# A change to a kernel

A Trainium2 kernel in raw Bass. Each change is traced through the code before it is run; then its result is given, and at the end why.

## The inputs

From the reference program:

~~~python
kernel_name = 'mk_cond_seq_d2_seqx_r4_7568c9'
~~~

The reference program's inputs, by name, type and shape:

~~~text
x: float32 [128, 64, 256]
cond_1024: float32 [128, 256]
L0_cond_mat_qkv_w: float32 [768, 256]
L0_cond_q_bias: float32 [256]
L0_cond_v_bias: float32 [256]
L0_cond_scale_mul: float32 [1, 16, 1, 1]
L0_cond_proj_w: float32 [256, 256]
L0_cond_proj_b: float32 [256]
L0_cond_ada_w: float32 [1536, 256]
L0_cond_ada_b: float32 [1536]
L0_cond_fc1_w: float32 [1024, 256]
L0_cond_fc1_b: float32 [1024]
L0_cond_fc2_w: float32 [256, 1024]
L0_cond_fc2_b: float32 [256]
L1_cond_norm_g: float32 [256]
L1_cond_norm_b: float32 [256]
L1_cond_Wq: float32 [256, 256]
L1_cond_bq: float32 [256]
L1_cond_Wk: float32 [256, 256]
L1_cond_bk: float32 [256]
L1_cond_Wv: float32 [256, 256]
L1_cond_bv: float32 [256]
L1_cond_emb_W: float32 [256, 512]
L1_cond_emb_b: float32 [512]
L1_cond_sn_g: float32 [256]
L1_cond_sn_b: float32 [256]
L1_cond_out_W: float32 [256, 256]
L1_cond_out_b: float32 [256]
~~~

## The kernel

This version passes the check below. Parts that the changes do not touch are left out, as marked.

~~~python
import math
from contextlib import ExitStack
import numpy as np
import concourse.bass as bass
from concourse import mybir
ALU = mybir.AluOpType
ACT = mybir.ActivationFunctionType
F32 = mybir.dt.float32
BF16 = mybir.dt.bfloat16
X_AXIS = mybir.AxisListType.X
P = 128
B, L, C = 128, 64, 256
H = 16
HD = C // H
D_FF = 1024
NC_ = C // P
SEQ = P // L
TILES = B // SEQ
UNROLL = 4
GROUPS = TILES // UNROLL
HPC = P // HD
G_ = HPC // 2
HI, LO = 0, 1
X_PARTS = (0, 1, 4, GROUPS)
LOG_100 = math.log(100.0)
LN2 = math.log(2.0)
class Tile:
    def __init__(self, j, u, unroll=UNROLL):
        self.j, self.u = j + u // unroll, u % unroll
        self.n = self.j * unroll + self.u
    def slot(self, slots):
        return self.u % slots
    def since(self, slots, each=1):
        if isinstance(self.n, int) and self.n < slots:
            return None
        return (self.n + 1 - slots) * each
    def rows(self, x):
        return x[:, bass.ds(self.j, 1), self.u]
def pipeline(eng, stages, tiles=TILES, unroll=UNROLL, reach=4):
    deepest = max(lag for lag, _ in stages)
    ahead = min(lag for lag, _ in stages)
    first = -(-(deepest + reach) // unroll)
    last = tiles // unroll + ahead // unroll
    def step(j, u, known):
        for lag, stage in stages:
            if known and not 0 <= unroll * j + u - lag < tiles:
                continue
            stage(Tile(j, u - lag, unroll))
    for s in range(unroll * (ahead // unroll), unroll * first):
        step(0, s, True)
    with eng.Fori(first, last) as j:
        for u in range(unroll):
            step(j, u, False)
    for s in range(unroll * last, tiles + deepest):
        step(0, s, True)
def condition_kernel(nc, x, cond, qkv_w, q_bias, v_bias, scale_mul, proj_w, proj_b, ada_w, ada_b,
                     fc1_w, fc1_b, fc2_w, fc2_b, norm_g, norm_b, wq, bq, wk, bk, wv, bv,
                     emb_w, emb_b, sn_g, sn_b, out_w, out_b, out):
    with ExitStack() as ctx:
        m = Shared(nc, ctx)
        setup(nc, m, x, cond, qkv_w, q_bias, v_bias, scale_mul, proj_w, proj_b, ada_w, ada_b,
              fc1_w, fc1_b, fc2_w, fc2_b, norm_g, norm_b, wq, bq, wk, bk, wv, bv,
              emb_w, emb_b, sn_g, sn_b, out_w, out_b)
        attention_pass(nc, m, x)
        feed_forward_pass(nc, m, fc2_w)
        linear_pass(nc, m, cond, out)
class Shared:
    def __init__(self, nc, ctx):
        def sb(name, shape, dt):
            return ctx.enter_context(nc.sbuf_tensor(name, shape, dt))
        self.x_all = sb("x_all", [P, GROUPS, UNROLL, C], F32)
        self.ident = sb("ident", [P, P], F32)
        self.minus_half = sb("minus_half", [P, UNROLL], F32)
        self.eps_norm3 = sb("eps_norm3", [P, 1], F32)
        self.eps_ln = sb("eps_ln", [P, 1], F32)
        self.scale1, self.shift1, self.scale2, self.shift2, self.scale3, self.shift3 = (
            sb(n, [P, NC_, B], F32) for n in ("scale1", "shift1", "scale2", "shift2", "scale3", "shift3"))
        self.gammas = nc.dram_tensor("gammas", [B, 2 * C], F32, kind="Internal").ap()
        self.w_qkv = sb("w_qkv", [P, NC_, 3 * C], F32)
        self.w_proj = sb("w_proj", [P, NC_, C], F32)
        self.w_fc1 = sb("w_fc1", [P, 2, NC_, D_FF], BF16)
        self.w_fc2 = sb("w_fc2", [P, 2, D_FF // P, C], BF16)
        self.w_qv3 = sb("w_qv3", [P, NC_, 2 * C], F32)
        self.w_k3 = sb("w_k3", [P, NC_, C], F32)
        self.w_out3 = sb("w_out3", [P, NC_, C], F32)
        self.fc1_full = sb("fc1_full", [P, NC_, D_FF], F32)
        self.x_here = [ctx.enter_context(nc.semaphore(f"x_here{i}")) for i in range(3)]
        self.ff_here = ctx.enter_context(nc.semaphore("ff_here"))
        self.linear_here = ctx.enter_context(nc.semaphore("linear_here"))
        self.b_qkv = sb("b_qkv", [P, 3 * C], F32)
        self.b_proj = sb("b_proj", [P, C], F32)
        self.b_fc2 = sb("b_fc2", [P, C], F32)
        self.b_qv3 = sb("b_qv3", [P, 2 * C], F32)
        self.b_out3 = sb("b_out3", [P, C], F32)
        self.b_fc1 = sb("b_fc1", [P, D_FF // P], F32)
        self.b_k3 = sb("b_k3", [P, NC_], F32)
        self.g_norm3 = sb("g_norm3", [P, NC_], F32)
        self.b_norm3 = sb("b_norm3", [P, NC_], F32)
        self.norm_weight = sb("norm_weight", [P, 2 * H], F32)
        self.log_256 = sb("log_256", [P, 1], F32)
        self.minus_shift = sb("minus_shift", [P, 1], F32)
        self.same_head = sb("same_head", [P, P], F32)
def setup(nc, m, x, cond, qkv_w, q_bias, v_bias, scale_mul, proj_w, proj_b, ada_w, ada_b,
          fc1_w, fc1_b, fc2_w, fc2_b, norm_g, norm_b, wq, bq, wk, bk, wv, bv,
          emb_w, emb_b, sn_g, sn_b, out_w, out_b):
    chunked = "(c p) n -> p c n"
    with ExitStack() as ctx:
        def sb(name, shape, dt=F32):
            return ctx.enter_context(nc.sbuf_tensor(name, shape, dt))
        def sem(name):
            return ctx.enter_context(nc.semaphore(name))
        cond_sb = sb("cond_sb", [P, C])
        cond_act = sb("cond_act", [P, C])
        cond_t = sb("cond_t", [P, NC_, B])
        w_ada = sb("w_ada", [P, NC_, 6 * C])
        w_emb = sb("w_emb", [P, NC_, 2 * C])
        b_ada_row = sb("b_ada_row", [P, 2 * C])
        b_ada = sb("b_ada", [P, 6 * NC_])
# ... lines 119 to 128 left out
        ps = [ctx.enter_context(nc.psum_tensor(f"set_ps{i}", [P, 512], F32)) for i in range(6)]
        cond_here = sem("cond_here")
        heads_here = sem("heads_here")
        ada_here = sem("ada_here")
        emb_here = sem("emb_here")
        attention_here = sem("attention_here")
        silu_done = sem("silu_done")
        exp_done = sem("exp_done")
# ... lines 137 to 144 left out
        gammas_stored = sem("gammas_stored")
        block = ctx.enter_context(nc.Block())
        def row(a):
            return a[None, :].to_broadcast([P, a.shape[0]])
        def column(a):
            return a.rearrange("(k p) -> p k", p=P)
        def load(eng, loads, signal):
            for to, source in loads:
                eng.dma_start(to, source, allow_slow_non_contiguous=True).then_inc(signal, 16)
        @block.sync
        def _(sp):
            load(sp, [(cond_sb[:], cond)], cond_here)
            load(sp, [(w_ada[:], ada_w.rearrange(chunked, p=P))], ada_here)
            load(sp, [(m.x_all[:, X_PARTS[0]:X_PARTS[1]], x_tiles(x)[:, X_PARTS[0]:X_PARTS[1]])], m.x_here[0])
            load(sp, [(m.w_qkv[:], qkv_w.rearrange(chunked, p=P))], attention_here)
            load(sp, [(w_emb[:], emb_w.rearrange(chunked, p=P))], emb_here)
            load(sp, [(m.w_proj[:], proj_w.rearrange(chunked, p=P))], attention_here)
            sp.wait_ge(gammas_made, 1)
            sp.dma_start(m.gammas, gamma_rows[:]).then_inc(gammas_stored, 16)
            sp.wait_ge(gammas_stored, 16)
            sp.wait_ge(attention_here, 16 * 5)
        @block.scalar
        def _(act):
            load(act, [(head_scale[:], scale_mul.rearrange("a h b c -> (a b c) h").to_broadcast([P, H]))], heads_here)
            load(act, [(b_ada_row[:], row(ada_b[0:2 * C])), (b_ada[:], column(ada_b))], ada_here)
            load(act, [(b_emb[:], column(emb_b)), (g_sn[:], column(sn_g)), (b_sn[:], column(sn_b))], emb_here)
            load(act, [(m.b_qkv[:, 0:C], row(q_bias)), (m.b_qkv[:, 2 * C:3 * C], row(v_bias)), (m.b_proj[:], row(proj_b))],
                 attention_here)
            act.wait_ge(cond_here, 16)
            act.activation(cond_act[:], cond_sb[:], ACT.Silu).then_inc(silu_done, 1)
            load(act, [(m.b_fc1[:], column(fc1_b)), (m.b_fc2[:], row(fc2_b))], m.ff_here)
            load(act, [(m.b_qv3[:, 0:C], row(bq)), (m.b_qv3[:, C:2 * C], row(bv)), (m.b_out3[:], row(out_b)),
                       (m.b_k3[:], column(bk)), (m.g_norm3[:], column(norm_g)), (m.b_norm3[:], column(norm_b))],
                 m.linear_here)
            act.wait_ge(heads_made, 1)
            act.activation(head_exp[:], head_scale[:], ACT.Exp).then_inc(exp_done, 1)
            act.wait_ge(consts_made, 8)
            act.activation(m.norm_weight[:, 0:H], head_scale[:], ACT.Exp, scale=-2.0)
            act.wait_ge(emb_here, 16 * 4)
            for i in (1, 2):
                part = slice(X_PARTS[i], X_PARTS[i + 1])
                load(act, [(m.x_all[:, part], x_tiles(x)[:, part])], m.x_here[i])
            load(act, [(m.fc1_full[:], fc1_w.rearrange(chunked, p=P))], m.ff_here)
            load(act, [(m.w_qv3[:, :, 0:C], wq.rearrange(chunked, p=P)), (m.w_qv3[:, :, C:2 * C], wv.rearrange(chunked, p=P)),
                      (m.w_k3[:], wk.rearrange(chunked, p=P)), (m.w_out3[:], out_w.rearrange(chunked, p=P))],
                 m.linear_here)
        @block.gpsimd
        def _(pool):
            pool.memset(m.ident[:], 0.0).then_inc(consts_made, 1)
            pool.memset(m.minus_half[:], -0.5).then_inc(consts_made, 1)
            pool.memset(m.b_qkv[:, C:2 * C], 0.0).then_inc(consts_made, 1)
            pool.memset(m.log_256[:], 8 * LN2).then_inc(consts_made, 1)
            pool.memset(m.norm_weight[:], 1.0).then_inc(consts_made, 1)
            pool.memset(m.eps_norm3[:], 1e-5).then_inc(consts_made, 1)
            pool.memset(m.eps_ln[:], 1e-6).then_inc(consts_made, 1)
            pool.memset(m.same_head[:], 1.0).then_inc(consts_made, 1)
            pool.wait_ge(consts_made, 8)
            pool.affine_select(out=m.ident[:], in_=m.ident[:], compare_op=ALU.not_equal, fill=1.0, base=0,
                               pattern=[[-1, P]], channel_multiplier=1).then_inc(consts_made, 1)
            pool.affine_select(out=band[:].rearrange("p (h e) -> p h e", e=HD),
                               in_=m.same_head[:].rearrange("p (h e) -> p h e", e=HD), compare_op=ALU.is_ge, fill=0.0,
                               base=0, pattern=[[-HD, HPC], [0, HD]], channel_multiplier=1).then_inc(consts_made, 1)
            pool.wait_ge(consts_made, 10)
            pool.affine_select(out=m.same_head[:].rearrange("p (h e) -> p h e", e=HD),
                               in_=band[:].rearrange("p (h e) -> p h e", e=HD), compare_op=ALU.is_ge, fill=0.0,
                               base=HD - 1, pattern=[[HD, HPC], [0, HD]], channel_multiplier=-1).then_inc(consts_made, 1)
            pool.wait_ge(consts_made, 11)
        @block.tensor
        def _(pe):
            pe.wait_ge(consts_made, 9)
            pe.wait_ge(silu_done, 1)
            for c in range(NC_):
                last = pe.transpose(ps[0][:, c * P:(c + 1) * P], cond_act[:, c * P:(c + 1) * P], m.ident[:])
            last.then_inc(transposed, 1)
            pe.wait_ge(cond_t_made, 1)
            pe.wait_ge(ada_here, 16 * 3)
            for c in range(NC_):
                last = pe.matmul(ps[1][:, :], cond_t[:, c, :], w_ada[:, c, 0:2 * C], start=(c == 0), stop=(c == NC_ - 1))
            last.then_inc(products, 1)
            for k in range(8):
                for c in range(NC_):
                    last = pe.matmul(ps[2 + k // 4][:, (k % 4) * B:(k % 4 + 1) * B],
                                     w_ada[:, c, 2 * C + k * P:2 * C + (k + 1) * P], cond_t[:, c, :],
                                     start=(c == 0), stop=(c == NC_ - 1))
            last.then_inc(products, 1)
            pe.wait_ge(emb_here, 16 * 4)
            for k in range(4):
                for c in range(NC_):
                    last = pe.matmul(ps[4][:, k * B:(k + 1) * B], w_emb[:, c, k * P:(k + 1) * P], cond_t[:, c, :],
                                     start=(c == 0), stop=(c == NC_ - 1))
            last.then_inc(products, 1)
        @block.vector
        def _(dve):
            dve.wait_ge(heads_here, 16)
            dve.tensor_scalar(head_scale[:], head_scale[:], LOG_100, None, ALU.min).then_inc(heads_made, 1)
            dve.wait_ge(heads_made, 1)
            dve.wait_ge(exp_done, 1)
            dve.tensor_reduce(top[:], head_exp[:], X_AXIS, ALU.max).then_inc(heads_made, 1)
            dve.wait_ge(heads_made, 2)
            dve.tensor_scalar(top[:], top[:], -80.0, 0.0, ALU.add, ALU.max).then_inc(heads_made, 1)
            dve.wait_ge(heads_made, 3)
            dve.tensor_scalar(m.minus_shift[:], top[:], -1.0, None, ALU.mult)
            dve.wait_ge(transposed, 1)
            dve.tensor_copy(cond_t[:], ps[0][:, 0:NC_ * B].rearrange("p (c b) -> p c b", c=NC_)).then_inc(cond_t_made, 1)
            dve.wait_ge(ada_here, 16 * 3)
            dve.wait_ge(products, 1)
            dve.tensor_tensor(gamma_rows[:], ps[1][:], b_ada_row[:], ALU.add).then_inc(gammas_made, 1)
            dve.wait_ge(products, 2)
            for k, (to, one) in enumerate(((m.scale1, 1.0), (m.scale2, 1.0), (m.shift1, 0.0), (m.shift2, 0.0))):
                for c in range(NC_):
                    i = k * NC_ + c
                    dve.tensor_scalar(to[:, c, :], ps[2 + i // 4][:, (i % 4) * B:(i % 4 + 1) * B],
                                      b_ada[:, 2 * NC_ + i:2 * NC_ + i + 1], one, ALU.add, ALU.add)
            dve.wait_ge(emb_here, 16 * 4)
            dve.tensor_scalar(b_sn_half[:], b_sn[:], 0.5, None, ALU.mult).then_inc(b_halved, 1)
            dve.wait_ge(products, 3)
            for c in range(NC_):
                dve.tensor_scalar(scale_plus[:, c, :], ps[4][:, c * B:(c + 1) * B], b_emb[:, c:c + 1], 1.0,
                                  ALU.add, ALU.add).then_inc(modulations, 1)
                dve.tensor_scalar(m.shift3[:, c, :], ps[4][:, (NC_ + c) * B:(NC_ + c + 1) * B],
                                  b_emb[:, NC_ + c:NC_ + c + 1], 0.5, ALU.add, ALU.mult).then_inc(modulations, 1)
            dve.wait_ge(modulations, 4)
            dve.wait_ge(b_halved, 1)
            for c in range(NC_):
                dve.tensor_scalar(m.scale3[:, c, :], scale_plus[:, c, :], g_sn[:, c:c + 1], 0.5, ALU.mult, ALU.mult)
                dve.scalar_tensor_tensor(m.shift3[:, c, :], scale_plus[:, c, :], b_sn_half[:, c:c + 1], m.shift3[:, c, :],
                                         ALU.mult, ALU.add)
def x_tiles(x):
    return x.rearrange("(j u s) l c -> (s l) j u c", s=SEQ, u=UNROLL)
def reuse(eng, sem, tile, slots, each=1):
    count = tile.since(slots, each)
    if count is not None:
        eng.wait_ge(sem, count)
def bank_free(eng, sem, tile, offset, each=1):
    n = tile.n + offset
    if isinstance(n, int):
        if n < 0:
            return
        n = min(n, TILES - 1)
    eng.wait_ge(sem, (n + 1) * each)
def attention_pass(nc, m, x):
    PAIRS = H // 2
    VW = HD + 1
    with ExitStack() as ctx:
        def sb(name, shape, dt=F32, slots=2):
            return [ctx.enter_context(nc.sbuf_tensor(f"{name}{i}", shape, dt)) for i in range(slots)]
        def sem(name):
            return ctx.enter_context(nc.semaphore(name))
        stats = sb("stats", [P, 6])
        mean_var = sb("mean_var", [P, 2], F32, 4)
        rstd = sb("rstd", [P, 1], F32, 4)
        x_hat = sb("x_hat", [P, C])
        x1_t = sb("x1_t", [P, NC_, P])
        qk = sb("qk", [P, 2 * C], F32, 4)
        v_full = sb("v_full", [P, C], F32, 4)
        v_split = sb("v_split", [P, 2, PAIRS, 2, HD], BF16)
# ... lines 301 to 315 left out
        ps_x = ctx.enter_context(nc.psum_tensor("ps_x", [P, 512], F32))
        ps_qk = ctx.enter_context(nc.psum_tensor("ps_qk", [P, 512], F32))
        ps_v = ctx.enter_context(nc.psum_tensor("ps_v", [P, 512], F32))
        ps_qkt = ctx.enter_context(nc.psum_tensor("ps_qkt", [P, 512], F32))
        ps_s = ctx.enter_context(nc.psum_tensor("ps_s", [P, SEQ, PAIRS, L], F32))
        ps_o = ctx.enter_context(nc.psum_tensor("ps_o", [P, SEQ, 512], F32))
# ... lines 322 to 367 left out
        block = ctx.enter_context(nc.Block())
        gamma1 = m.gammas.rearrange("(j u s) n -> s j u n", s=SEQ, u=UNROLL)
        @block.sync
        def _(sp):
            def load_gain(t):
                if isinstance(t.n, int):
                    reuse(sp, branch_gained, t, 4)
                for s in range(SEQ):
                    source = gamma1[s:s + 1, bass.ds(t.j, 1), t.u, 0:C]
                    sp.dma_start(gain[t.slot(4)][s * L:(s + 1) * L, :],
                                 source.rearrange("s j n -> (s j) n").to_broadcast([L, C])
                                 ).then_inc(gain_here[t.slot(4)], 16)
            def place_k(t):
                if t.since(2) is None:
                    sp.wait_ge(k_cleared, 2)
                sp.wait_ge(qk_lo_made, t.n + 1)
                a = t.slot(2)
                for g in range(G_):
                    for r in range(2):
                        rows = slice((2 * g + r) * HD, (2 * g + r + 1) * HD)
                        sp.dma_start(
                            k_pairs[a][rows, :, :, :, g, r, :].rearrange("p a c s k -> p (a c s) k"),
                            qk_t[a][rows, 1].rearrange("p a c (s k) -> p (a c s) k", s=SEQ)
                        ).then_inc(k_pairs_here[a], 16)
            pipeline(sp, [(4, place_k), (8, load_gain)])
            sp.wait_ge(x_updated, TILES)
            sp.wait_ge(m.ff_here, 16 * 3)
        @block.gpsimd
        def _(pool):
            for a in range(4):
                pool.memset(v_pairs[a][:], 0.0).then_inc(cleared, 1)
            pool.wait_ge(cleared, 4)
            for a in range(4):
                for r in range(2):
                    pool.memset(v_pairs[a][r * L:(r + 1) * L, :, HI, r, :, HD:VW], 1.0).then_inc(ones_set, 1)
            pool.wait_ge(ones_set, 8)
            def rstd_of(t):
                a = t.slot(2)
                reuse(pool, x_hat_made, t, 4)
                pool.wait_ge(mean_made, t.n + 1)
                pool.tensor_tensor(rstd[t.slot(4)][:], mean_var[t.slot(4)][:, 1:2], m.eps_ln[:], ALU.add).then_inc(var_eps_made, 1)
                pool.wait_ge(var_eps_made, t.n + 1)
                pool.tensor_tensor(rstd[t.slot(4)][:], rstd[t.slot(4)][:], m.minus_half[:, 0:1], ALU.pow).then_inc(rstd_made, 1)
            def normalise(t):
                a = t.slot(2)
                pool.wait_ge(factors_made, t.n + 1)
                reuse(pool, qk_turned, t, 2)
                pool.tensor_tensor(heads(qk_hat[a][:]), heads(qk[t.slot(4)][:]), over_channels(factors[a][:]), ALU.mult
                                   ).then_inc(qk_hat_made, 1)
            def update(t):
                a = t.slot(2)
                pool.wait_ge(branch_made, t.n + 1)
                pool.wait_ge(gain_here[t.slot(4)], (t.j + 1) * 16 * SEQ)
                pool.tensor_tensor(branch[a][:], branch[a][:], gain[t.slot(4)][:], ALU.mult).then_inc(branch_gained, 1)
            def add(t):
                a = t.slot(2)
                pool.wait_ge(branch_gained, t.n + 1)
                pool.tensor_tensor(t.rows(m.x_all), t.rows(m.x_all), branch[a][:, None, :], ALU.add
                                   ).then_inc(x_updated, 1)
            def split_fc1(t):
                if isinstance(t.n, int) and t.n == TILES - 1:
                    pool.wait_ge(fc1_hi_made, 1)
                    pool.tensor_tensor(m.w_fc1[:, LO], m.fc1_full[:], m.w_fc1[:, HI], ALU.subtract)
            def e_lo(t):
                a = t.slot(2)
                pool.wait_ge(exp_made, t.n + 1)
                reuse(pool, pv_done, t, 2)
                pool.tensor_tensor(flat(e_split[a][:, LO]), flat(e_full[a][:]), flat(e_split[a][:, HI]), ALU.subtract
                                   ).then_inc(e_lo_made, 1)
            pipeline(pool, [(4, normalise), (1, rstd_of), (10, update), (10, add), (6, e_lo), (7, split_fc1)])
        @block.scalar
        def _(act):
            def modulate_second(t):
                a = t.slot(2)
                act.wait_ge(x1_made, t.n + 1)
                reuse(act, qkv_done, t, 2)
                for s in range(SEQ):
                    act.activation(x1_t[a][:, 1, s * L:(s + 1) * L], ps_xt[:, P + s * L:P + (s + 1) * L], ACT.Identity,
                                   bias=by_seq(m.shift1, 1, t, s), scale=by_seq(m.scale1, 1, t, s)
                                   ).then_inc(x1_second, 1)
            def square(t):
                a = t.slot(2)
                act.wait_ge(qk_biased, t.n + 1)
                reuse(act, norms_made, t, 2)
                act.activation(squares[a][:], qk[t.slot(4)][:], ACT.Square).then_inc(squared, 1)
            def v_hi(t):
                a = t.slot(2)
                act.wait_ge(v_biased, t.n + 1)
                reuse(act, v_placed, t, 2)
                act.activation(v_split[a][:, HI].rearrange("p k r e -> p (k r e)"), v_full[t.slot(4)][:], ACT.Copy
                               ).then_inc(v_hi_made, 1)
            def logs(t):
                a = t.slot(2)
                act.wait_ge(norms_weighted, t.n + 1)
                reuse(act, factors_made, t, 2)
                act.activation(log_norms[a][:], norms[a][:], ACT.Ln, scale=65536.0).then_inc(logs_made, 1)
            def factor(t):
                a = t.slot(2)
                act.wait_ge(logs_made, t.n + 1)
                reuse(act, qk_hat_made, t, 2)
                act.activation(factors[a][:], log_norms[a][:], ACT.Exp, bias=m.log_256[:], scale=-0.5).then_inc(factors_made, 1)
            def qk_hi(t):
                a = t.slot(2)
                act.wait_ge(qk_turned, t.n + 1)
                reuse(act, scores_done, t, 2)
                act.activation(qk_t[a][:, :, HI].rearrange("p w c k -> p w (c k)"),
                               ps_qkt[:, :].rearrange("p (w k) -> p w k", w=2), ACT.Copy).then_inc(qk_hi_made, 1)
            def split_fc1(t):
                if isinstance(t.n, int) and t.n == TILES - 1:
                    act.wait_ge(m.ff_here, 16 * 3)
                    act.activation(m.w_fc1[:, HI], m.fc1_full[:], ACT.Copy).then_inc(fc1_hi_made, 1)
            def high_exponentials(t):
                a = t.slot(2)
                act.wait_ge(scores_done, t.n + 1)
                reuse(act, pv_done, t, 2)
                act.activation(flat(e_split[a][:, HI]), flat(ps_s[:]), ACT.Exp, bias=m.minus_shift[:])
            def full_exponentials(t):
                a = t.slot(2)
                reuse(act, e_lo_made, t, 2)
                act.activation(flat(e_full[a][:]), flat(ps_s[:]), ACT.Exp, bias=m.minus_shift[:]).then_inc(exp_made, 1)
            def o_copy(t):
                a = t.slot(2)
                act.wait_ge(o_turned, t.n + 1)
                reuse(act, proj_done, t, 2)
                act.activation(o_t[a][:].rearrange("p c k -> p (c k)"), ps_ot, ACT.Copy).then_inc(o_t_made, 1)
            act.preload_act_table_set("natural_log_exp_and_others")
            pipeline(act, [(3, square), (6, high_exponentials), (2, modulate_second), (4, split_fc1), (4, qk_hi),
                           (6, full_exponentials), (3, logs), (3, factor), (4, v_hi), (8, o_copy)])
        @block.tensor
        def _(pe):
# ... lines 498 to 548 left out
            def qkv(t):
# ... lines 550 to 558 left out
                for c in range(NC_):
                    last = pe.matmul(ps_vv, x1_t[a][:, c, :], m.w_qkv[:, c, 2 * C:3 * C], start=(c == 0), stop=(c == NC_ - 1))
                last.then_inc(qkv_done, 1)
            def turn_x(t):
# ... lines 563 to 568 left out
                last.then_inc(x_hat_t, 1)
            pipeline(pe, [(6, scores), (4, turn_qk), (9, project), (7, probs_v), (8, turn_o), (2, qkv), (1, turn_x)])
        @block.vector
        def _(dve):
# ... lines 573 to 580 left out
            def modulate(t):
# ... lines 582 to 584 left out
                for s in range(SEQ):
                    at = slice(s * L, (s + 1) * L)
                    last = dve.tensor_scalar(x1_t[a][:, 0, at], ps_xt[:, at], by_seq(m.scale1, 0, t, s),
                                             by_seq(m.shift1, 0, t, s), ALU.mult, ALU.add)
                last.then_inc(x1_made, 1)
            def residual(t):
                a = t.slot(2)
                dve.wait_ge(proj_done, t.n + 1)
                reuse(dve, x_updated, t, 2)
                dve.tensor_tensor(branch[a][:], ps_y, m.b_proj[:], ALU.add).then_inc(branch_made, 1)
# ... lines 595 to 601 left out
            def place_v(t):
                a = t.slot(2)
                dve.wait_ge(v_lo_made, t.n + 1)
                reuse(dve, pv_done, t, 4)
                if isinstance(t.n, int) and t.n < 4:
                    dve.wait_ge(cleared, 4)
                for s in range(SEQ):
# ... lines 609 to 612 left out
            def outputs(t):
                a = t.slot(2)
                dve.wait_ge(pv_done, t.n + 1)
                dve.reciprocal(inv_sum[a][:], o_blocks[:, :, :, 0, :, HD]).then_inc(sums_inverted, 1)
                dve.wait_ge(sums_inverted, t.n + 1)
                reuse(dve, o_turned, t, 2)
                for g in range(2):
                    for s in range(SEQ):
                        to = o_full[a][s * L:(s + 1) * L, :].rearrange("p (k g r e) -> p k g r e", g=2, r=2, e=HD)[:, :, g]
                        last = dve.tensor_tensor(
                            to, o_blocks[g * L:(g + 1) * L, s, :, g, :, 0:HD],
                            inv_sum[a][g * L:(g + 1) * L, s, :, :, None].to_broadcast([L, PAIRS // 2, 2, HD]), ALU.mult)
                last.then_inc(o_made, 1)
            def statistics(t):
                a = t.slot(2)
                if isinstance(t.n, int) and t.n in (0, UNROLL, 2 * UNROLL):
                    dve.wait_ge(m.x_here[t.n // UNROLL], 16)
                if not isinstance(t.n, int) or t.n:
                    dve.wait_ge(stats_made, t.n)
                reuse(dve, mean_made, t, 2)
                reuse(dve, x_hat_made, t, 4)
                dve.bn_stats(stats[a][:], t.rows(m.x_all).rearrange("p j n -> p (j n)")).then_inc(stats_made, 1)
            def aggregate(t):
                a = t.slot(2)
                if t.n is TILES - 1:
                    dve.wait_ge(stats_made, TILES)
                    dve.wait_ge(x_hat_made, TILES - 4)
                dve.bn_aggr(mean_var[t.slot(4)][:], stats[a][:]).then_inc(mean_made, 1)
            def qk_lo(t):
# ... lines 642 to 646 left out
            def hat(t):
                a = t.slot(2)
                dve.wait_ge(rstd_made, t.n + 1)
                reuse(dve, x_hat_t, t, 2)
                dve.tensor_scalar(x_hat[a][:, None, :], t.rows(m.x_all), mean_var[t.slot(4)][:, 0:1], rstd[t.slot(4)][:],
                                  ALU.subtract, ALU.mult).then_inc(x_hat_made, 1)
            def biases(t):
# ... lines 654 to 660 left out
            for a in range(2):
                dve.memset(k_pairs[a][:], 0.0).then_inc(k_cleared, 1)
            pipeline(dve, [(3, biases), (2, modulate), (8, outputs), (5, place_v), (3, reduce_norms), (4, qk_lo),
                           (1, hat), (9, residual), (-1, statistics), (0, aggregate), (4, v_low)])
def half(t, each):
    return ((t.j * UNROLL + t.u) // 2 + 1) * each if isinstance(t.j, int) else (t.j * (UNROLL // 2) + t.u // 2 + 1) * each
def heads(a):
    return a.rearrange("p (h e) -> p h e", e=HD)
def over_channels(a):
    return a[:, :, None].to_broadcast([a.shape[0], a.shape[1], HD])
def flat(a):
    names = " ".join("abcdef"[:len(a.shape) - 1])
    return a.rearrange(f"p {names} -> p ({names})")
def by_seq(a, c, t, s):
    return a[:, c, :].rearrange("p (j k) -> p j k", k=UNROLL * SEQ)[:, bass.ds(t.j, 1), t.u * SEQ + s]
def feed_forward_pass(nc, m, fc2_w):
    T = UNROLL
    BLOCKS = TILES // T
    SPLITS = ((HI, HI), (HI, LO), (LO, HI))
    F_CHUNKS = D_FF // P
    N = T * P
    with ExitStack() as ctx:
        def sb(name, shape, dt=F32, slots=2):
            return [ctx.enter_context(nc.sbuf_tensor(f"f_{name}{i}", shape, dt)) for i in range(slots)]
        def sem(name):
            return ctx.enter_context(nc.semaphore(f"f_{name}"))
        fc2_full = sb("fc2_full", [P, F_CHUNKS, C], F32, 1)[0]
        stats = sb("stats", [P, T, 6])
        mean_var = sb("mean_var", [P, T, 2])
# ... lines 690 to 697 left out
        ps_t = ctx.enter_context(nc.psum_tensor("f_ps_t", [P, NC_, N], F32))
        ps_h = [ctx.enter_context(nc.psum_tensor(f"f_ps_h{i}", [P, N], F32)) for i in range(4)]
        ps_y = ctx.enter_context(nc.psum_tensor("f_ps_y", [P, T, C], F32))
        gain_here = [sem(f"gain_here{i}") for i in range(2)]
        fc2_here = sem("fc2_here")
        w_hi_made = sem("w_hi_made")
        w_lo_made = sem("w_lo_made")
# ... lines 705 to 721 left out
        x_updated = sem("x_updated")
        block = ctx.enter_context(nc.Block())
        gamma2 = m.gammas.rearrange("(b u s) n -> s b u n", s=SEQ, u=T)
        def rows(t):
            return m.x_all[:, bass.ds(t.n, 1)].rearrange("p b u n -> p (b u) n")
        def by_block(a, t):
            a = a[:].rearrange("p c (b s) -> p c b s", s=T * SEQ)[:, :, bass.ds(t.n, 1), :]
            return a.rearrange("p c b s -> p c (b s)")[:, :, :, None].to_broadcast([P, NC_, T * SEQ, L])
        def run(eng, stages):
            pipeline(eng, stages, BLOCKS, 2, 2)
        @block.sync
        def _(sp):
            sp.dma_start(fc2_full[:], fc2_w.rearrange("(c p) n -> p c n", p=P)).then_inc(fc2_here, 16)
            sp.wait_ge(m.linear_here, 16 * 10)
        @block.gpsimd
        def _(pool):
            def shift(t):
                pool.wait_ge(x_scaled, t.n + 1)
                pool.tensor_tensor(x2[:].rearrange("p c (s l) -> p c s l", l=L),
                                   x2[:].rearrange("p c (s l) -> p c s l", l=L), by_block(m.shift2, t), ALU.add
                                   ).then_inc(x2_made, 1)
            def rstd_of(t):
                a = t.slot(2)
                reuse(pool, x_hat_made, t, 2, T)
                pool.wait_ge(mean_made, (t.n + 1) * T)
                pool.tensor_tensor(rstd[a][:], mean_var[a][:, :, 1], m.eps_ln[:].to_broadcast([P, T]), ALU.add
                                   ).then_inc(var_eps_made, 1)
                pool.wait_ge(var_eps_made, t.n + 1)
                pool.tensor_tensor(rstd[a][:], rstd[a][:], m.minus_half[:], ALU.pow).then_inc(rstd_made, 1)
            def update(t):
                a = t.slot(2)
                pool.wait_ge(branch_made, t.n + 1)
                pool.wait_ge(gain_here[a], (t.j + 1) * 16 * SEQ)
                pool.tensor_tensor(branch[a][:], branch[a][:], gain[a][:], ALU.mult).then_inc(branch_gained, 1)
            def add(t):
                a = t.slot(2)
                pool.wait_ge(branch_gained, t.n + 1)
                pool.tensor_tensor(rows(t), rows(t), branch[a][:], ALU.add).then_inc(x_updated, 1)
            def split_fc2(t):
                if isinstance(t.n, int) and t.n == 0:
                    pool.wait_ge(w_hi_made, 1)
                    pool.tensor_tensor(m.w_fc2[:, LO], fc2_full[:], m.w_fc2[:, HI], ALU.subtract).then_inc(w_lo_made, 1)
            def h_low_odd(t):
                a = t.slot(2)
                for f in range(1, F_CHUNKS, 2):
                    pool.wait_ge(h_made, t.n * F_CHUNKS + f + 1)
                    pool.tensor_tensor(h_split[a][:, LO, f], h[f % 4][:], h_split[a][:, HI, f], ALU.subtract
                                       ).then_inc(h_lo_odd, 1)
            run(pool, [(2, shift), (2, split_fc2), (0, rstd_of), (5, update), (5, add), (3, h_low_odd)])
        @block.scalar
        def _(act):
            def load_gain(t):
                a = t.slot(2)
                reuse(act, branch_gained, t, 2)
                for s in range(SEQ):
                    source = gamma2[s:s + 1, bass.ds(t.n, 1), :, C:2 * C].rearrange("s b u n -> (s b) u n")
                    act.dma_start(gain[a][s * L:(s + 1) * L], source.to_broadcast([L, T, C])
                                  ).then_inc(gain_here[a], 16)
            def split_fc2(t):
                if isinstance(t.n, int) and t.n == 0:
                    act.wait_ge(fc2_here, 16)
                    act.activation(m.w_fc2[:, HI], fc2_full[:], ACT.Copy).then_inc(w_hi_made, 1)
            def x2_high(t):
                a = t.slot(2)
                act.wait_ge(x2_made, t.n + 1)
                reuse(act, fc1_done, t, 2, F_CHUNKS)
                act.activation(x2_split[a][:, HI], x2[:], ACT.Copy).then_inc(x2_hi_made, 1)
            def gelus(t):
                a = t.slot(2)
                reuse(act, fc2_done, t, 2, 2)
                for f in range(F_CHUNKS):
                    act.wait_ge(fc1_done, t.n * F_CHUNKS + f + 1)
                    if f >= 4 or not isinstance(t.n, int) or t.n > 0:
                        half_way = t.n * (F_CHUNKS // 2) + f // 2 - 1
                        act.wait_ge(h_lo_odd if f % 2 else h_lo_even, half_way)
                    act.activation(h_split[a][:, HI, f], ps_h[f % 4][:], ACT.Gelu, bias=m.b_fc1[:, f:f + 1])
                    act.activation(h[f % 4][:], ps_h[f % 4][:], ACT.Gelu, bias=m.b_fc1[:, f:f + 1]).then_inc(h_made, 1)
            run(act, [(0, split_fc2), (4, load_gain), (2, x2_high), (3, gelus)])
        @block.tensor
        def _(pe):
            def fc2(t, tiles):
                a = t.slot(2)
                pe.wait_ge(h_lo_even, (t.n + 1) * (F_CHUNKS // 2))
                pe.wait_ge(h_lo_odd, (t.n + 1) * (F_CHUNKS // 2))
                if isinstance(t.n, int) and t.n == 0:
                    pe.wait_ge(w_lo_made, 1)
                reuse(pe, branch_made, t, 1)
                for i in tiles:
                    for f in range(F_CHUNKS):
                        for k, (hs, ws) in enumerate(SPLITS):
                            last = pe.matmul(ps_y[:, i], h_split[a][:, hs, f, i * P:(i + 1) * P], m.w_fc2[:, ws, f],
                                             start=(f == 0 and k == 0), stop=(f == F_CHUNKS - 1 and k == 2))
                last.then_inc(fc2_done, 1)
            def fc2_first(t):
                fc2(t, range(T // 2))
            def fc2_second(t):
                fc2(t, range(T // 2, T))
            def turn_x(t):
                a = t.slot(2)
                pe.wait_ge(x_hat_made, (t.n + 1) * T)
                reuse(pe, x_scaled, t, 1)
                for i in range(T):
                    for c in range(NC_):
                        last = pe.transpose(ps_t[:, c, i * P:(i + 1) * P], x_hat[a][:, i, c * P:(c + 1) * P], m.ident[:])
                last.then_inc(x_turned, 1)
            def fc1(t, chunks):
                a = t.slot(2)
                pe.wait_ge(x2_lo_made, t.n + 1)
                for f in chunks:
                    if f >= 4 or not isinstance(t.n, int) or t.n > 0:
                        pe.wait_ge(h_made, t.n * F_CHUNKS + f - 3)
                    for k, (ws, xs) in enumerate(SPLITS):
                        for c in range(NC_):
                            last = pe.matmul(ps_h[f % 4][:], m.w_fc1[:, ws, c, f * P:(f + 1) * P], x2_split[a][:, xs, c],
                                             start=(k == 0 and c == 0), stop=(k == 2 and c == NC_ - 1))
                    last.then_inc(fc1_done, 1)
            def fc1_first(t):
                fc1(t, range(F_CHUNKS // 2))
            def fc1_second(t):
                fc1(t, range(F_CHUNKS // 2, F_CHUNKS))
            run(pe, [(3, fc1_first), (4, fc2_first), (3, fc1_second), (1, turn_x), (4, fc2_second)])
        @block.vector
        def _(dve):
            def scale(t):
                dve.wait_ge(x_turned, t.n + 1)
                reuse(dve, x2_hi_made, t, 1)
                reuse(dve, x2_lo_made, t, 1)
                dve.tensor_tensor(x2[:].rearrange("p c (s l) -> p c s l", l=L),
                                  ps_t[:].rearrange("p c (s l) -> p c s l", l=L), by_block(m.scale2, t), ALU.mult
                                  ).then_inc(x_scaled, 1)
            def hat(t):
                a = t.slot(2)
                dve.wait_ge(rstd_made, t.n + 1)
                reuse(dve, x_turned, t, 2)
                for i in range(T):
                    dve.tensor_scalar(x_hat[a][:, i], rows(t)[:, i], mean_var[a][:, i, 0:1], rstd[a][:, i:i + 1],
                                      ALU.subtract, ALU.mult).then_inc(x_hat_made, 1)
            def statistics(t):
                a = t.slot(2)
                if not isinstance(t.n, int) or t.n:
                    dve.wait_ge(stats_made, t.n * T)
                reuse(dve, x_hat_made, t, 2, T)
                for i in range(T):
                    dve.bn_stats(stats[a][:, i], rows(t)[:, i]).then_inc(stats_made, 1)
            def aggregate(t):
                a = t.slot(2)
                if t.n is BLOCKS - 1:
                    dve.wait_ge(stats_made, BLOCKS * T)
                    dve.wait_ge(x_hat_made, (BLOCKS - 2) * T)
                for i in range(T):
                    dve.bn_aggr(mean_var[a][:, i], stats[a][:, i]).then_inc(mean_made, 1)
            def x2_low(t):
                a = t.slot(2)
                dve.wait_ge(x2_hi_made, t.n + 1)
                reuse(dve, fc1_done, t, 2, F_CHUNKS)
                dve.tensor_tensor(x2_split[a][:, LO], x2[:], x2_split[a][:, HI], ALU.subtract).then_inc(x2_lo_made, 1)
            def residual(t):
                a = t.slot(2)
                dve.wait_ge(fc2_done, (t.n + 1) * 2)
                reuse(dve, x_updated, t, 2)
                dve.tensor_tensor(branch[a][:], ps_y[:], m.b_fc2[:, None, :].to_broadcast([P, T, C]), ALU.add
                                  ).then_inc(branch_made, 1)
            def h_low_even(t):
                a = t.slot(2)
                reuse(dve, fc2_done, t, 2, 2)
                for f in range(0, F_CHUNKS, 2):
                    dve.wait_ge(h_made, t.n * F_CHUNKS + f + 1)
                    dve.tensor_tensor(h_split[a][:, LO, f], h[f % 4][:], h_split[a][:, HI, f], ALU.subtract
                                      ).then_inc(h_lo_even, 1)
            run(dve, [(2, scale), (1, hat), (-1, statistics), (0, aggregate), (2, x2_low), (3, h_low_even),
                      (4, residual)])
def linear_pass(nc, m, cond, out):
    SPLITS = ((HI, HI), (HI, LO), (LO, HI))
    Y_LAG = 8
    NK = NC_ * SEQ
    with ExitStack() as ctx:
        def sb(name, shape, dt=F32, slots=2):
            return [ctx.enter_context(nc.sbuf_tensor(f"l_{name}{i}", shape, dt)) for i in range(slots)]
        def ps(name, shape):
            return ctx.enter_context(nc.psum_tensor(f"l_{name}", shape, F32))
        def sem(name):
            return ctx.enter_context(nc.semaphore(f"l_{name}"))
# ... lines 904 to 980 left out
        def k_of(a):
            return a[:, 0:C].rearrange("p (k l) -> p k l", l=L)
        def q_of(a):
            return a[:, C:2 * C].rearrange("p (h e) -> p h e", e=HD)
        def by_token(a):
            return a[:, :, None].to_broadcast([P, NK, L])
        def by_seq_over_tokens(a, t):
            a = a[:].rearrange("p c (j u s) -> p c j u s", u=UNROLL, s=SEQ)[:, :, bass.ds(t.j, 1), t.u, :]
            return a.rearrange("p c j s -> p c (j s)")[:, :, :, None].to_broadcast([P, NC_, SEQ, L])
        def tokens_by_seq(a):
            return a.rearrange("p c (s l) -> p c s l", l=L)
        @block.sync
        def _(sp):
            sp.wait_ge(stored, 16 * GROUPS)
        @block.gpsimd
        def _(pool):
            def update(t):
                a = t.slot(2)
                pool.wait_ge(branch_made, t.n + 1)
                pool.wait_ge(gate_here[t.slot(4)], (t.j + 1) * 16 * SEQ)
                pool.tensor_tensor(branch[a][:], branch[a][:], gate[t.slot(4)][:], ALU.mult).then_inc(branch_gained, 1)
            def add(t):
                a = t.slot(2)
                pool.wait_ge(branch_gained, t.n + 1)
                pool.tensor_tensor(t.rows(m.x_all), t.rows(m.x_all), branch[a][:, None, :], ALU.add
                                   ).then_inc(x_updated, 1)
            def kv_low(t):
                a = t.slot(2)
                pool.wait_ge(kv_hi_made, t.n + 1)
                reuse(pool, y_done, t, 2)
                pool.tensor_tensor(kv_split[a][:, LO], kv[a][:], kv_split[a][:, HI], ALU.subtract
                                   ).then_inc(kv_lo_made, 1)
            def softmax(t):
                a = t.slot(2)
                pool.wait_ge(sums_inverted, t.n + 1)
                pool.tensor_tensor(k_of(kq[t.slot(4)]), k_of(kq[t.slot(4)]), by_token(sums[t.slot(4)][:, 0:NK]), ALU.mult
                                   ).then_inc(softmax_made, 1)
                pool.tensor_tensor(q_of(kq[t.slot(4)]), q_of(kq[t.slot(4)]), over_channels(sums[t.slot(4)][:, NK:]), ALU.mult
                                   ).then_inc(softmax_made, 1)
            def lower(t):
                a = t.slot(2)
                pool.wait_ge(tops_made, t.n + 1)
                pool.tensor_tensor(q_of(kq[t.slot(4)]), q_of(kq[t.slot(4)]), over_channels(q_tops[a][:]), ALU.subtract
                                   ).then_inc(q_lowered, 1)
            def v_low(t):
                pool.wait_ge(v_hi_made, t.n + 1)
                reuse(pool, kv_done, t, 4)
                pool.tensor_tensor(v_split[t.slot(4)][:, LO], v_full[t.slot(4)][:], v_split[t.slot(4)][:, HI],
                                   ALU.subtract).then_inc(v_lo_made, 1)
            def inverse_deviations(t):
                a = t.slot(2)
                first = isinstance(t.n, int) and t.n < Y_LAG
                pool.wait_ge(mean_made, t.n + 1)
                reuse(pool, x_hat_made, t, 2)
                if not first:
                    pool.wait_ge(y_mean_made, t.n + 1 - Y_LAG)
                power(a, slice(0, 1 if first else 2), t.n + 1)
            def last_inverse_deviations(t):
                if isinstance(t.n, int) and t.n + Y_LAG >= TILES:
                    pool.wait_ge(y_mean_made, t.n + 1)
                    power((t.n + Y_LAG) % 2, slice(1, 2), t.n + Y_LAG + 1)
            def power(a, which, nth):
                width = which.stop - which.start
                pool.tensor_tensor(rstd[a][:, which], mean_var[a][:, which, 1], m.eps_norm3[:].to_broadcast([P, width]),
                                   ALU.add).then_inc(var_eps_made, 1)
                pool.wait_ge(var_eps_made, nth)
                pool.tensor_tensor(rstd[a][:, which], rstd[a][:, which], m.minus_half[:, 0:width], ALU.pow
                                   ).then_inc(rstd_made, 1)
            pipeline(pool, [(5, softmax), (0, inverse_deviations), (Y_LAG, last_inverse_deviations), (4, lower),
                            (7, kv_low), (12, update), (5, v_low), (12, add)])
        @block.scalar
        def _(act):
# ... lines 1053 to 1058 left out
            def store(t):
                if t.u == UNROLL - 1:
                    act.wait_ge(x_updated, t.n + 1)
                    act.dma_start(x_tiles(out)[:, bass.ds(t.j, 1)], m.x_all[:, bass.ds(t.j, 1)]).then_inc(stored, 16)
            def modulate(t):
                a = t.slot(2)
# ... lines 1065 to 1071 left out
            def tanhs(t):
                a = t.slot(2)
                act.wait_ge(z_made, (t.n + 1) * NK)
                act.activation(tanh[a][:], z_t[a][:], ACT.Tanh).then_inc(tanh_made, 1)
# ... lines 1076 to 1085 left out
            def q_exponentials(t):
                act.wait_ge(q_lowered, t.n + 1)
                act.activation(kq[t.slot(4)][:, C:2 * C], kq[t.slot(4)][:, C:2 * C], ACT.Exp).then_inc(q_exp_made, 1)
# ... lines 1089 to 1185 left out
        def _(dve):
# ... lines 1187 to 1197 left out
            def y_statistics(t):
                a = t.slot(2)
                dve.wait_ge(y_done, t.n + 1)
                reuse(dve, y_hat_made, t, 2)
                dve.bn_stats(y_stats[a][:], ps_y[:]).then_inc(y_stats_made, 1)
# ... lines 1203 to 1220 left out
            def kq_low(t):
                a = t.slot(2)
                dve.wait_ge(kq_hi_made, t.n + 1)
                dve.tensor_tensor(kq_t[t.slot(4)][:, LO], ps_kq[:], kq_t[t.slot(4)][:, HI], ALU.subtract).then_inc(kq_lo_made, 1)
# ... lines 1225 to 1246 left out
            def k_top_bias(t):
                a = t.slot(2)
                dve.wait_ge(k_top_found, t.n + 1)
                dve.tensor_tensor(k_tops[a][:], k_tops[a][:], k_bias, ALU.add).then_inc(k_top_biased, 1)
# ... lines 1251 to 1260 left out
            def statistics(t):
                a = t.slot(2)
                if not isinstance(t.n, int) or t.n:
                    dve.wait_ge(stats_made, t.n)
                reuse(dve, x_hat_made, t, 2)
                dve.bn_stats(stats[a][:], t.rows(m.x_all).rearrange("p j n -> p (j n)")).then_inc(stats_made, 1)
            def aggregate(t):
                a = t.slot(2)
# ... lines 1269 to 1282 left out
_INS = ["x", "cond_1024", "L0_cond_mat_qkv_w", "L0_cond_q_bias", "L0_cond_v_bias", "L0_cond_scale_mul",
# ... lines 1284 to 1287 left out
_TURNED = {"L0_cond_mat_qkv_w", "L0_cond_proj_w", "L0_cond_ada_w", "L0_cond_fc1_w", "L0_cond_fc2_w"}
def kernel(**inputs):
# ... lines 1290 to 1293 left out
    for name in _INS:
# ... lines 1295 to 1297 left out
        args.append(nc.dram_tensor(f"in_{name}", a.shape, mybir.dt.from_np(a.dtype), kind="ExternalInput").ap())
    args.append(nc.dram_tensor("out_0", (B, L, C), F32, kind="ExternalOutput").ap())
# ... lines 1300 to 1303 left out
~~~

## The check

Each version is built for the chip and then run in the instruction-level simulator with its race detector on. The run must end, and the outputs must be finite and agree with the reference within bounds. A version can fail by a data race, a semaphore race, a deadlock, NaN or inf, wrong values, a read of memory that it has not written, or a refusal by the build. The simulator fills memory that was never written with NaN and refuses most reads of bytes that still belong to an earlier tile. The race detector takes semaphore waits and drains, with what follows from them, as order. Queue order serves between TensorE's matmuls and transposes, except in the row-tile case below; on another engine it does not order a compute instruction's write after an earlier compute instruction's read, whatever the distance. It also counts as data races, when nothing orders them, two engines on one PSUM bank and 32-partition quadrant, reads included; two matmuls from different row tiles of one tiling mode into one bank and quadrant; and two Pool instructions in which different Q7 cores both read or both write the same 16 partitions, the cores being counted from each operand's start partition. A wait on an engine's compute instruction covers its earlier compute instructions. Most reads of SBUF or PSUM bytes last written under another tensor's name are refused, padding included.

## Change 1, to the kernel above

~~~diff
--- before.py
+++ after.py
@@ -21,6 +21,7 @@
 HPC = P // HD
 G_ = HPC // 2
 HI, LO = 0, 1
+CHUNKED = "(c p) n -> p c n"
 X_PARTS = (0, 1, 4, GROUPS)
 LOG_100 = math.log(100.0)
 LN2 = math.log(2.0)
@@ -61,8 +62,8 @@
         setup(nc, m, x, cond, qkv_w, q_bias, v_bias, scale_mul, proj_w, proj_b, ada_w, ada_b,
               fc1_w, fc1_b, fc2_w, fc2_b, norm_g, norm_b, wq, bq, wk, bk, wv, bv,
               emb_w, emb_b, sn_g, sn_b, out_w, out_b)
-        attention_pass(nc, m, x)
-        feed_forward_pass(nc, m, fc2_w)
+        attention_pass(nc, m, x, fc1_w)
+        feed_forward_pass(nc, m, fc2_w, wq, wk, wv, out_w)
         linear_pass(nc, m, cond, out)
 class Shared:
     def __init__(self, nc, ctx):
@@ -103,7 +104,6 @@
 def setup(nc, m, x, cond, qkv_w, q_bias, v_bias, scale_mul, proj_w, proj_b, ada_w, ada_b,
           fc1_w, fc1_b, fc2_w, fc2_b, norm_g, norm_b, wq, bq, wk, bk, wv, bv,
           emb_w, emb_b, sn_g, sn_b, out_w, out_b):
-    chunked = "(c p) n -> p c n"
     with ExitStack() as ctx:
         def sb(name, shape, dt=F32):
             return ctx.enter_context(nc.sbuf_tensor(name, shape, dt))
@@ -154,14 +154,16 @@
         @block.sync
         def _(sp):
             load(sp, [(cond_sb[:], cond)], cond_here)
-            load(sp, [(w_ada[:], ada_w.rearrange(chunked, p=P))], ada_here)
+            load(sp, [(w_ada[:], ada_w.rearrange(CHUNKED, p=P))], ada_here)
             load(sp, [(m.x_all[:, X_PARTS[0]:X_PARTS[1]], x_tiles(x)[:, X_PARTS[0]:X_PARTS[1]])], m.x_here[0])
-            load(sp, [(m.w_qkv[:], qkv_w.rearrange(chunked, p=P))], attention_here)
-            load(sp, [(w_emb[:], emb_w.rearrange(chunked, p=P))], emb_here)
-            load(sp, [(m.w_proj[:], proj_w.rearrange(chunked, p=P))], attention_here)
+            load(sp, [(m.w_qkv[:], qkv_w.rearrange(CHUNKED, p=P))], attention_here)
+            load(sp, [(w_emb[:], emb_w.rearrange(CHUNKED, p=P))], emb_here)
+            load(sp, [(m.w_proj[:], proj_w.rearrange(CHUNKED, p=P))], attention_here)
             sp.wait_ge(gammas_made, 1)
             sp.dma_start(m.gammas, gamma_rows[:]).then_inc(gammas_stored, 16)
             sp.wait_ge(gammas_stored, 16)
+            part = slice(X_PARTS[1], X_PARTS[2])
+            load(sp, [(m.x_all[:, part], x_tiles(x)[:, part])], m.x_here[1])
             sp.wait_ge(attention_here, 16 * 5)
         @block.scalar
         def _(act):
@@ -180,14 +182,6 @@
             act.activation(head_exp[:], head_scale[:], ACT.Exp).then_inc(exp_done, 1)
             act.wait_ge(consts_made, 8)
             act.activation(m.norm_weight[:, 0:H], head_scale[:], ACT.Exp, scale=-2.0)
-            act.wait_ge(emb_here, 16 * 4)
-            for i in (1, 2):
-                part = slice(X_PARTS[i], X_PARTS[i + 1])
-                load(act, [(m.x_all[:, part], x_tiles(x)[:, part])], m.x_here[i])
-            load(act, [(m.fc1_full[:], fc1_w.rearrange(chunked, p=P))], m.ff_here)
-            load(act, [(m.w_qv3[:, :, 0:C], wq.rearrange(chunked, p=P)), (m.w_qv3[:, :, C:2 * C], wv.rearrange(chunked, p=P)),
-                      (m.w_k3[:], wk.rearrange(chunked, p=P)), (m.w_out3[:], out_w.rearrange(chunked, p=P))],
-                 m.linear_here)
         @block.gpsimd
         def _(pool):
             pool.memset(m.ident[:], 0.0).then_inc(consts_made, 1)
@@ -282,9 +276,10 @@
             return
         n = min(n, TILES - 1)
     eng.wait_ge(sem, (n + 1) * each)
-def attention_pass(nc, m, x):
+def attention_pass(nc, m, x, fc1_w):
     PAIRS = H // 2
     VW = HD + 1
+    FIRST_OF_PART = [UNROLL * g for g in X_PARTS[:3]]
     with ExitStack() as ctx:
         def sb(name, shape, dt=F32, slots=2):
             return [ctx.enter_context(nc.sbuf_tensor(f"{name}{i}", shape, dt)) for i in range(slots)]
@@ -377,6 +372,12 @@
                     sp.dma_start(gain[t.slot(4)][s * L:(s + 1) * L, :],
                                  source.rearrange("s j n -> (s j) n").to_broadcast([L, C])
                                  ).then_inc(gain_here[t.slot(4)], 16)
+            def load_later(t):
+                if isinstance(t.n, int) and t.n < GROUPS - X_PARTS[2]:
+                    group = slice(X_PARTS[2] + t.n, X_PARTS[2] + t.n + 1)
+                    sp.dma_start(m.x_all[:, group], x_tiles(x)[:, group]).then_inc(m.x_here[2], 16)
+                elif isinstance(t.n, int) and t.n == GROUPS - X_PARTS[2]:
+                    sp.dma_start(m.fc1_full[:], fc1_w.rearrange(CHUNKED, p=P)).then_inc(m.ff_here, 16)
             def place_k(t):
                 if t.since(2) is None:
                     sp.wait_ge(k_cleared, 2)
@@ -389,7 +390,7 @@
                             k_pairs[a][rows, :, :, :, g, r, :].rearrange("p a c s k -> p (a c s) k"),
                             qk_t[a][rows, 1].rearrange("p a c (s k) -> p (a c s) k", s=SEQ)
                         ).then_inc(k_pairs_here[a], 16)
-            pipeline(sp, [(4, place_k), (8, load_gain)])
+            pipeline(sp, [(4, place_k), (0, load_later), (8, load_gain)])
             sp.wait_ge(x_updated, TILES)
             sp.wait_ge(m.ff_here, 16 * 3)
         @block.gpsimd
@@ -625,8 +626,9 @@
                 last.then_inc(o_made, 1)
             def statistics(t):
                 a = t.slot(2)
-                if isinstance(t.n, int) and t.n in (0, UNROLL, 2 * UNROLL):
-                    dve.wait_ge(m.x_here[t.n // UNROLL], 16)
+                if isinstance(t.n, int) and t.n in FIRST_OF_PART:
+                    part = FIRST_OF_PART.index(t.n)
+                    dve.wait_ge(m.x_here[part], 16 * (GROUPS - X_PARTS[2] if part == 2 else 1))
                 if not isinstance(t.n, int) or t.n:
                     dve.wait_ge(stats_made, t.n)
                 reuse(dve, mean_made, t, 2)
@@ -673,7 +675,7 @@
     return a.rearrange(f"p {names} -> p ({names})")
 def by_seq(a, c, t, s):
     return a[:, c, :].rearrange("p (j k) -> p j k", k=UNROLL * SEQ)[:, bass.ds(t.j, 1), t.u * SEQ + s]
-def feed_forward_pass(nc, m, fc2_w):
+def feed_forward_pass(nc, m, fc2_w, wq, wk, wv, out_w):
     T = UNROLL
     BLOCKS = TILES // T
     SPLITS = ((HI, HI), (HI, LO), (LO, HI))
@@ -731,7 +733,9 @@
             pipeline(eng, stages, BLOCKS, 2, 2)
         @block.sync
         def _(sp):
-            sp.dma_start(fc2_full[:], fc2_w.rearrange("(c p) n -> p c n", p=P)).then_inc(fc2_here, 16)
+            sp.dma_start(fc2_full[:], fc2_w.rearrange(CHUNKED, p=P)).then_inc(fc2_here, 16)
+            for to, source in ((m.w_qv3[:, :, 0:C], wq), (m.w_qv3[:, :, C:2 * C], wv), (m.w_k3[:], wk), (m.w_out3[:], out_w)):
+                sp.dma_start(to, source.rearrange(CHUNKED, p=P)).then_inc(m.linear_here, 16)
             sp.wait_ge(m.linear_here, 16 * 10)
         @block.gpsimd
         def _(pool):
~~~

### Trace

**Step 1. The hunks, in order.**
- `CHUNKED` becomes a module constant and the local `chunked` goes.
- `attention_pass` gains `fc1_w`; `feed_forward_pass` gains `wq, wk, wv, out_w`.
- Setup, sync: same loads by the new name, plus a load of `x_all` groups 1 to 3 on `m.x_here[1]` after the gamma store.
- Setup, scalar: loses `act.wait_ge(emb_here, 16 * 4)`, both later x loads, the fc1 load (`ff_here`) and four linear weight loads (`linear_here`).
- Attention: `FIRST_OF_PART`; new sync stage `load_later`, lag 0, touching `x_all`, `x_here[2]`, `fc1_full`, `ff_here`.
- DVE `statistics`: new tiles and counts for the `x_here` waits.
- Feed-forward, sync: four weight loads on `linear_here`.

**Step 2. Constants.** SEQ = 128/64 = 2, TILES = 64, GROUPS = 16, `X_PARTS` = (0, 1, 4, 16), `FIRST_OF_PART` = [0, 4, 16].

**Step 3. Names.** Is any use of `chunked` left among the printed lines? The fc1 and linear loads that used it are removed, the others are renamed. The calls pass `fc1_w` and `wq, wk, wv, out_w`, all parameters of `condition_kernel`, and the signatures take them in the same order. Closed.

**Step 4. The removed scalar wait on `emb_here`.** What relied on it? `w_emb` is read by TensorE after its own `pe.wait_ge(emb_here, 16 * 4)`, and `b_emb`, `g_sn`, `b_sn` by DVE after `dve.wait_ge(emb_here, 16 * 4)`. The wait only held back the scalar queue's large loads. Nothing printed depends on it for order.

**Step 5. Groups 1 to 3 of x.** The load is issued in setup and is in flight when setup ends. Its first reader is `bn_stats` of tile 4. `statistics` at n = 4 finds part 1 and waits for `x_here[1]` ≥ 16; one DMA raises it by 16. Tiles 4 to 15 lie in groups 1 to 3, so moving the part-2 wait from n = 8 to n = 16 is consistent with the parts. Later readers such as `hat` run behind the statistics chain. `x_all` belongs to `Shared`, so it outlives setup.

**Step 6. Does the part-2 wait get emitted?** DVE stages have largest lag 9 and smallest -1. `first` = ceil((9 + 4)/4) = 4, so the known steps are s = -4 to 15. `statistics` has lag -1, so s = 15 gives Tile(0, 16): j = 4, u = 0, n = 16, a Python int. The condition holds and DVE waits for `x_here[2]` ≥ 16 × 12 = 192. It fits by exactly one step. The following loop starts at j = 4 with n = 17.

**Step 7. Do the twelve x loads get emitted?** The sync pipeline is now `[(4, place_k), (0, load_later), (8, load_gain)]`. Largest lag 8, so `first` = ceil((8 + 4)/4) = 3; smallest lag 0, so `last` = 64/4 + 0 = 16. The known prologue is s = 0 to 11. `load_later` sees n = 0 to 11:
- n = 0: `t.n < GROUPS - X_PARTS[2]`, 0 < 12, group 4 loaded.
- n = 6: group 10 loaded.
- n = 11: group 15 loaded.

Twelve DMAs, 192 in all. The wait is for the full sum of the DMAs on that semaphore, so no intermediate count is trusted; the Trainium skill's DMA page says only the full increment means the data has landed.

**Step 8. Can the x loads block on the tile that waits for them?** At s = 11 the sync queue must pass `place_k` of tile 7, which waits `qk_lo_made` ≥ 8. DVE makes `qk_lo` of tile 7 at its step 11, four steps before it blocks at s = 15. `load_gain` at s = 11 is tile 3, whose `since(4)` is None, so it adds no wait. The body of `qk_lo` is partly left out, but no cycle shows here. Closed.

**Step 9. Does the fc1 load get emitted?** The branch is `elif isinstance(t.n, int) and t.n == GROUPS - X_PARTS[2]:`, that is n == 12, with lag 0, so step s = 12 is needed as a known step. The prologue is `range(0, 12)` and ends at s = 11. Step 12 is the first trip of `eng.Fori(3, 16)`: j is the loop's variable, u = 0, and `self.n = self.j * unroll + self.u` is an expression, not an int. That is the very distinction `since` and `bank_free` make with `isinstance(self.n, int)`. The body is built once for all trips, and in it `load_later` emits nothing for any of its four u values. The epilogue runs s = 64 to 71; with lag 0 `0 <= s < 64` is false, so `load_later` is skipped there too. The DMA into `m.fc1_full` is therefore never issued by any instruction.

**Step 10. What follows on `ff_here`?** The remaining increments are the scalar queue's two loads in setup, `m.b_fc1` and `m.b_fc2`: 32 in total. The waits:
- scalar `split_fc1` (lag 4) at n = 63: scalar `last` = 16 + 2//4 = 16, so epilogue step 67 is known and gives int 63; it emits `act.wait_ge(m.ff_here, 16 * 3)`, 48.
- sync ends the pass with `sp.wait_ge(m.ff_here, 16 * 3)`, 48.

Could another increment supply the missing 16? The feed-forward sync block adds to `fc2_here` and `linear_here` only, and comes after this block anyway. Both waits stay at 32. Pool's `pool.wait_ge(fc1_hi_made, 1)` hangs behind the scalar one. So `fc1_full` is not read unwritten: the wait stands before the activation that reads it.

**Step 11. Sync's changed `last`.** It was 16 + 4//4 = 17 and is now 16. Tiles 60 to 63 of `place_k` move into the epilogue, s = 64 to 67, and `load_gain` tiles 56 to 63 are known there. They now wait `branch_gained` ≥ n - 3, for example 53 at n = 56, which Pool reaches. `place_k` at n ≥ 60 has `since(2)` not None, so `k_cleared` is not awaited again. Every tile is still covered once.

**Step 12. `linear_here`.** Scalar gives six increments, feed-forward sync four: 160, the count of `sp.wait_ge(m.linear_here, 16 * 10)`. The destinations are in `Shared` and have no other printed writers. These loads would be sound if the run got that far.

**Step 13. Weighing.** The x loads and their waits hold by counts, and no access printed before the end of the attention pass is left unordered. The missing fc1 DMA is certain on every schedule: the prologue has twelve steps, the branch needs the thirteenth. The first consequence is a wait for 48 on a semaphore that stays at 32, on both the scalar and sync engines near the end of the attention pass. The forecast is a hang there.

Verdict before the run: it deadlocks (chance of passing: 3 in 100).

### Result

The version deadlocked.

~~~text
DeadlockException: Deadlock detected!
simulate(): machine quiescent with 42 timeline(s) still parked — deadlock:
  core 0 I-1366: parked on SemWait { wait: SyncWait { sync_type: semaphore, id: 103, ant_name: Some("ff_here"), wait_mode: sem_ge_imm, wait_value: Some(48), wait_reg: None }, receive_overhead_ns: 8 }
  core 0 I-3377: parked on SemWait { wait: SyncWait { sync_type: semaphore, id: 156, ant_name: Some("exp_made"), wait_mode: sem_ge_imm, wait_value: Some(62), wait_reg: None }, receive_overhead_ns: 29 }
~~~

## Trying a fix

Steps 9 and 10 found this: `ff_here` stays at 32 below 48. The count of the second line, `exp_made` at 62, is the one that Pool's `e_lo` of tile 61 waits for, behind the blocked scalar queue. The fc1 load must go out in a known step; n = 11 keeps it after every x load.

~~~diff
--- before.py
+++ after.py
@@ -377,5 +377,5 @@
                     group = slice(X_PARTS[2] + t.n, X_PARTS[2] + t.n + 1)
                     sp.dma_start(m.x_all[:, group], x_tiles(x)[:, group]).then_inc(m.x_here[2], 16)
-                elif isinstance(t.n, int) and t.n == GROUPS - X_PARTS[2]:
+                if isinstance(t.n, int) and t.n == GROUPS - X_PARTS[2] - 1:
                     sp.dma_start(m.fc1_full[:], fc1_w.rearrange(CHUNKED, p=P)).then_inc(m.ff_here, 16)
             def place_k(t):
~~~

At s = 11 the sync queue issues group 15 and then the fc1 load, once each, because only one known step has n = 11. `ff_here` reaches 48, which frees the scalar and sync waits, and `fc1_full` is read after its data. No space is added. What remains is a fault hidden behind the hang: the feed-forward weight loads on `linear_here` have not yet run, though their count of 160 fits. Chance of passing: 93 in 100.

The patched version passed the check.

The run confirms that the fc1 load is issued and both passes behind the hang finish; a chip was not tried. The patch cures the fault and gives up no part of the change. The load could also stand unguarded before `pipeline(sp, ...)`, though then ahead of the x loads of `load_later`. Right after the pipeline it would still hang: inside the pipeline `load_gain` of tile 62 waits for `branch_gained` ≥ 59, and Pool, stopped at `e_lo` of tile 61 behind the scalar wait for 48, raises it no further than 58. "Frees the scalar and sync waits" is loose: sync was stopped inside its pipeline, at `load_gain` of tile 62 at the latest, before its own wait. The second line need not be Pool's `e_lo` itself: TensorE's waits are left out.

## Why change 1 failed

In this kernel a stage guarded by `isinstance(t.n, int)` emits code only for the steps that `pipeline` runs outside `eng.Fori`; inside its loops `t.n` is an expression, and the branch is simply not built. Which tiles those are follows from that engine's own lags and `reach`. Before the change the fc1 load was a plain line of setup's scalar block, with no guard to miss. By the code a chip would hang as well: nothing would raise the semaphore to the awaited count (not run).

The trace in hindsight. The forecast was right, by the real cause. Step 9 decided it, and the sum in step 10 agrees with the parked wait. Step 13 is false in one detail, that sync also meets the wait for 48: `sp.wait_ge(x_updated, TILES)` stands before that wait, and Pool cannot pass `e_lo` of tile 61, so its last `add` calls never run and `x_updated` does not reach 64. Sync stops earlier still, at `load_gain` of tile 62 at the latest: the "which Pool reaches" of step 11 holds for its example of 53, but in this version not for 59 at n = 62 or 60 at n = 63. Step 8 rested on a partly left-out `qk_lo`. The patched version's passing run settles that doubt in the simulator, and agrees with steps 5 to 7 on the x loads and step 12 on the `linear_here` loads; it says nothing of a chip. The trace did not predict the second parked wait, on `exp_made`. Nor does Pool reach the `fc1_hi_made` wait that step 10 names: that wait belongs to its step 70, and `e_lo` of tile 61 holds it at step 67.

To carry over. When a load is moved into a software-pipeline stage guarded by `isinstance(t.n, int)`, compute from that engine's lags and `reach` which tile numbers are Python ints, and check that each one-time index falls among them.
